# Final-stage truncation of the L1 feed-forward block: adding and subtracting the rounding constant moved from the Vector engine to the Scalar engine

A Trainium2 kernel in raw Bass, reviewed for correctness before it was run.

## The reference

~~~python
import numpy as np
import jax
import jax.numpy as jnp
def _softmax(x, axis=-1):
    return jax.nn.softmax(x, axis=axis)
def _gelu(x):
    return jax.nn.gelu(x, approximate=True)
def _silu(x):
    return jax.nn.silu(x)
def _sigmoid(x):
    return jax.nn.sigmoid(x)
def _layernorm(x, axis=-1, eps=1e-05):
    m = jnp.mean(x, axis=axis, keepdims=True)
    v = jnp.var(x, axis=axis, keepdims=True)
    return (x - m) / jnp.sqrt(v + eps)
def _scatter_add(tgt, idx, src, axis=0):
    return tgt.at[idx].add(src)
def _segment_sum(src, seg, n):
    return jax.ops.segment_sum(src, seg, n)
kernel_name = 'mk_macaron_d2_jaxref_r8_6a3c23'
def setup_inputs(seed: int=0):
    np.random.seed(seed)
    _w = jnp.asarray
    def _L0_attn_setup():
        import jax, jax.numpy as jnp
        import numpy as np
        Q_DIM = 512
        N_HEADS = 32
        HEAD_DIM = 128
        INNER = N_HEADS * HEAD_DIM
        EPS = 1e-06
        def rms_norm(x, w):
            xf = x.astype(jnp.float32)
            var = jnp.mean(xf * xf, axis=-1, keepdims=True)
            return (w.astype(jnp.float32) * xf * jax.lax.rsqrt(var + EPS)).astype(x.dtype)
        key = jax.random.key(seed)
        ks = jax.random.split(key, 12)
        s = 1.0 / np.sqrt(Q_DIM)
        return {'hidden_states': jax.random.normal(ks[0], (2, 256, Q_DIM), dtype=jnp.float32), 'Wq': jax.random.normal(ks[1], (Q_DIM, INNER), dtype=jnp.float32) * s, 'bq': jnp.zeros((INNER,), dtype=jnp.float32), 'Wk': jax.random.normal(ks[2], (Q_DIM, INNER), dtype=jnp.float32) * s, 'bk': jnp.zeros((INNER,), dtype=jnp.float32), 'Wv': jax.random.normal(ks[3], (Q_DIM, INNER), dtype=jnp.float32) * s, 'bv': jnp.zeros((INNER,), dtype=jnp.float32), 'Wo': jax.random.normal(ks[4], (INNER, Q_DIM), dtype=jnp.float32) * s, 'bo': jnp.zeros((Q_DIM,), dtype=jnp.float32), 'gq': jnp.ones((INNER,), dtype=jnp.float32), 'gk': jnp.ones((INNER,), dtype=jnp.float32)}
    _L0_attn_in = _L0_attn_setup()
    def _L0_ffn_setup():
        import jax, jax.numpy as jnp
        import numpy as np
        M = 512
        K = 512
        def _make_2to4_mask(key, shape):
            scores = jax.random.normal(key, shape)
            g = scores.reshape(shape[0], shape[1] // 4, 4)
            rank = jnp.argsort(jnp.argsort(-jnp.abs(g), axis=-1), axis=-1)
            return (rank < 2).reshape(shape).astype(jnp.float32)
        key = jax.random.key(seed)
        k_x, k_w12, k_b12, k_w3, k_b3, k_m = jax.random.split(key, 6)
        x = jax.random.normal(k_x, (4, 256, K), dtype=jnp.float32)
        w12_dense = jax.random.normal(k_w12, (2 * M, K), dtype=jnp.float32) * (1.0 / np.sqrt(K))
        mask12 = _make_2to4_mask(k_m, (2 * M, K))
        w12 = w12_dense * mask12
        b12 = jax.random.normal(k_b12, (2 * M,), dtype=jnp.float32) * 0.01
        w3 = jax.random.normal(k_w3, (M, M), dtype=jnp.float32) * (1.0 / np.sqrt(M))
        b3 = jax.random.normal(k_b3, (M,), dtype=jnp.float32) * 0.01
        return {'x': x, 'w12': w12, 'b12': b12, 'w3': w3, 'b3': b3}
    _L0_ffn_in = _L0_ffn_setup()
    def _L1_attn_setup():
        import jax, jax.numpy as jnp
        import numpy as np
        B, S, HID = (2, 512, 512)
        H, HKV, D = (32, 8, 128)
        G = H // HKV
        EPS = 1e-06
        def _reference_tuple_inner(hidden_states, Wq, bq, Wk, bk, Wv, bv, Wo, M, z):
            b, s, _ = hidden_states.shape
            q = (hidden_states @ Wq.T + bq).reshape(b, s, H, D)
            k = (hidden_states @ Wk.T + bk).reshape(b, s, HKV, D)
            v = (hidden_states @ Wv.T + bv).reshape(b, s, HKV, D)
            sig_q = jax.nn.elu(q) + 1.0
            sig_k = jax.nn.elu(k) + 1.0
            q_sel = sig_q[:, :, ::G, :]
            num = jnp.einsum('bshd,hde->bshe', q_sel, M)
            den = jnp.einsum('bshd,hd->bsh', q_sel, z)[..., None] + EPS
            retrieved = num / den
            out_heads = jnp.repeat(retrieved, G, axis=2)
            output = out_heads.reshape(b, s, H * D) @ Wo.T
            M_new = M + jnp.einsum('bshd,bshe->hde', sig_k, v)
            z_new = z + sig_k.sum(axis=(0, 1))
            return (output, M_new, z_new)
        key = jax.random.key(seed)
        ks = jax.random.split(key, 10)
        s = 0.02
        return {'hidden_states': jax.random.normal(ks[0], (B, S, HID), jnp.float32), 'Wq': jax.random.normal(ks[1], (H * D, HID), jnp.float32) * s, 'bq': jnp.zeros((H * D,), jnp.float32), 'Wk': jax.random.normal(ks[2], (HKV * D, HID), jnp.float32) * s, 'bk': jnp.zeros((HKV * D,), jnp.float32), 'Wv': jax.random.normal(ks[3], (HKV * D, HID), jnp.float32) * s, 'bv': jnp.zeros((HKV * D,), jnp.float32), 'Wo': jax.random.normal(ks[4], (HID, H * D), jnp.float32) * s, 'M': jax.random.normal(ks[5], (HKV, D, D), jnp.float32), 'z': jax.random.uniform(ks[6], (HKV, D), jnp.float32) * 100.0 + 1.0}
    _L1_attn_in = _L1_attn_setup()
    def _L1_ffn_setup():
        import jax, jax.numpy as jnp
        import numpy as np
        HIDDEN = 512
        INTER = 1376
        def _ternary_quantize(w):
            scale = jnp.mean(jnp.abs(w))
            return jnp.clip(jnp.round(w / scale), -1.0, 1.0) * scale
        key = jax.random.key(seed)
        kx, kg, ku, kd = jax.random.split(key, 4)
        x = jax.random.normal(kx, (2, 256, HIDDEN), dtype=jnp.float32)
        w_gate = _ternary_quantize(jax.random.normal(kg, (INTER, HIDDEN), dtype=jnp.float32) * 0.02)
        w_up = _ternary_quantize(jax.random.normal(ku, (INTER, HIDDEN), dtype=jnp.float32) * 0.02)
        w_down = _ternary_quantize(jax.random.normal(kd, (HIDDEN, INTER), dtype=jnp.float32) * 0.02)
        return {'x': x, 'w_gate': w_gate, 'w_up': w_up, 'w_down': w_down}
    _L1_ffn_in = _L1_ffn_setup()
    _d = {'L0_attn_hidden_states': _L0_attn_in['hidden_states'], 'L0_attn_Wq': _L0_attn_in['Wq'], 'L0_attn_bq': _L0_attn_in['bq'], 'L0_attn_Wk': _L0_attn_in['Wk'], 'L0_attn_bk': _L0_attn_in['bk'], 'L0_attn_Wv': _L0_attn_in['Wv'], 'L0_attn_bv': _L0_attn_in['bv'], 'L0_attn_Wo': _L0_attn_in['Wo'], 'L0_attn_bo': _L0_attn_in['bo'], 'L0_attn_gq': _L0_attn_in['gq'], 'L0_attn_gk': _L0_attn_in['gk'], 'L0_ffn_w12': _L0_ffn_in['w12'], 'L0_ffn_b12': _L0_ffn_in['b12'], 'L0_ffn_w3': _L0_ffn_in['w3'], 'L0_ffn_b3': _L0_ffn_in['b3'], 'L1_attn_Wq': _L1_attn_in['Wq'], 'L1_attn_bq': _L1_attn_in['bq'], 'L1_attn_Wk': _L1_attn_in['Wk'], 'L1_attn_bk': _L1_attn_in['bk'], 'L1_attn_Wv': _L1_attn_in['Wv'], 'L1_attn_bv': _L1_attn_in['bv'], 'L1_attn_Wo': _L1_attn_in['Wo'], 'L1_attn_M': _L1_attn_in['M'], 'L1_attn_z': _L1_attn_in['z'], 'L1_ffn_w_gate': _L1_ffn_in['w_gate'], 'L1_ffn_w_up': _L1_ffn_in['w_up'], 'L1_ffn_w_down': _L1_ffn_in['w_down']}
    _x0 = _d['L0_attn_hidden_states']
    _d['L0_attn_hidden_states'] = jax.random.normal(jax.random.fold_in(jax.random.key(seed), 1), (1, 1024, 512), dtype=_x0.dtype)
    del _x0
    return _d
def reference(L0_attn_hidden_states, L0_attn_Wq, L0_attn_bq, L0_attn_Wk, L0_attn_bk, L0_attn_Wv, L0_attn_bv, L0_attn_Wo, L0_attn_bo, L0_attn_gq, L0_attn_gk, L0_ffn_w12, L0_ffn_b12, L0_ffn_w3, L0_ffn_b3, L1_attn_Wq, L1_attn_bq, L1_attn_Wk, L1_attn_bk, L1_attn_Wv, L1_attn_bv, L1_attn_Wo, L1_attn_M, L1_attn_z, L1_ffn_w_gate, L1_ffn_w_up, L1_ffn_w_down):
    def _L0_attn_ref(hidden_states, Wq, bq, Wk, bk, Wv, bv, Wo, bo, gq, gk):
        import jax, jax.numpy as jnp
        import numpy as np
        Q_DIM = 512
        N_HEADS = 32
        HEAD_DIM = 128
        INNER = N_HEADS * HEAD_DIM
        EPS = 1e-06
        def rms_norm(x, w):
            xf = x.astype(jnp.float32)
            var = jnp.mean(xf * xf, axis=-1, keepdims=True)
            return (w.astype(jnp.float32) * xf * jax.lax.rsqrt(var + EPS)).astype(x.dtype)
        B, S, _ = hidden_states.shape
        q = hidden_states @ Wq + bq
        k = hidden_states @ Wk + bk
        v = hidden_states @ Wv + bv
        q = rms_norm(q, gq)
        k = rms_norm(k, gk)
        q = q.reshape(B, S, N_HEADS, HEAD_DIM).transpose(0, 2, 1, 3)
        k = k.reshape(B, S, N_HEADS, HEAD_DIM).transpose(0, 2, 1, 3)
        v = v.reshape(B, S, N_HEADS, HEAD_DIM).transpose(0, 2, 1, 3)
        scale = 1.0 / np.sqrt(HEAD_DIM)
        attn = jnp.einsum('bhqd,bhkd->bhqk', q.astype(jnp.float32), k.astype(jnp.float32)) * scale
        attn = jax.nn.softmax(attn, axis=-1)
        out = jnp.einsum('bhqk,bhkd->bhqd', attn, v.astype(jnp.float32))
        out = out.transpose(0, 2, 1, 3).reshape(B, S, INNER).astype(hidden_states.dtype)
        return out @ Wo + bo
    def _L0_ffn_ref(x, w12, b12, w3, b3):
        import jax, jax.numpy as jnp
        import numpy as np
        M = 512
        K = 512
        def _make_2to4_mask(key, shape):
            scores = jax.random.normal(key, shape)
            g = scores.reshape(shape[0], shape[1] // 4, 4)
            rank = jnp.argsort(jnp.argsort(-jnp.abs(g), axis=-1), axis=-1)
            return (rank < 2).reshape(shape).astype(jnp.float32)
        x12 = jnp.einsum('bsk,mk->bsm', x, w12) + b12
        x1, x2 = jnp.split(x12, 2, axis=-1)
        x4 = jax.nn.silu(x1) * x2
        return jnp.einsum('bsm,nm->bsn', x4, w3) + b3
    def _L1_attn_ref(hidden_states, Wq, bq, Wk, bk, Wv, bv, Wo, M, z):
        import jax, jax.numpy as jnp
        import numpy as np
        B, S, HID = (2, 512, 512)
        H, HKV, D = (32, 8, 128)
        G = H // HKV
        EPS = 1e-06
        def _reference_tuple_inner(hidden_states, Wq, bq, Wk, bk, Wv, bv, Wo, M, z):
            b, s, _ = hidden_states.shape
            q = (hidden_states @ Wq.T + bq).reshape(b, s, H, D)
            k = (hidden_states @ Wk.T + bk).reshape(b, s, HKV, D)
            v = (hidden_states @ Wv.T + bv).reshape(b, s, HKV, D)
            sig_q = jax.nn.elu(q) + 1.0
            sig_k = jax.nn.elu(k) + 1.0
            q_sel = sig_q[:, :, ::G, :]
            num = jnp.einsum('bshd,hde->bshe', q_sel, M)
            den = jnp.einsum('bshd,hd->bsh', q_sel, z)[..., None] + EPS
            retrieved = num / den
            out_heads = jnp.repeat(retrieved, G, axis=2)
            output = out_heads.reshape(b, s, H * D) @ Wo.T
            M_new = M + jnp.einsum('bshd,bshe->hde', sig_k, v)
            z_new = z + sig_k.sum(axis=(0, 1))
            return (output, M_new, z_new)
        return _reference_tuple_inner(hidden_states, Wq, bq, Wk, bk, Wv, bv, Wo, M, z)[0]
    def _L1_ffn_ref(x, w_gate, w_up, w_down):
        import jax, jax.numpy as jnp
        import numpy as np
        HIDDEN = 512
        INTER = 1376
        def _ternary_quantize(w):
            scale = jnp.mean(jnp.abs(w))
            return jnp.clip(jnp.round(w / scale), -1.0, 1.0) * scale
        xf = x.astype(jnp.float32) / 128.0
        gate = jnp.einsum('bsh,ih->bsi', xf, w_gate)
        up = jnp.einsum('bsh,ih->bsi', xf, w_up)
        inter = jax.nn.silu(gate) * up
        inter_q = jnp.trunc(jnp.clip(inter * 128.0, -128.0, 127.0)).astype(jnp.int8)
        down = jnp.einsum('bsi,hi->bsh', inter_q.astype(jnp.float32), w_down)
        out = jnp.trunc(jnp.clip(down * 128.0, -128.0, 127.0)).astype(jnp.int8)
        return out
    x = L0_attn_hidden_states
    x = x + 0.5 * _L0_ffn_ref(_layernorm(x, axis=-1), L0_ffn_w12, L0_ffn_b12, L0_ffn_w3, L0_ffn_b3)
    x = x + _L0_attn_ref(_layernorm(x, axis=-1), L0_attn_Wq, L0_attn_bq, L0_attn_Wk, L0_attn_bk, L0_attn_Wv, L0_attn_bv, L0_attn_Wo, L0_attn_bo, L0_attn_gq, L0_attn_gk)
    x = x + 0.5 * _L0_ffn_ref(_layernorm(x, axis=-1), L0_ffn_w12, L0_ffn_b12, L0_ffn_w3, L0_ffn_b3)
    x = x + 0.5 * _L1_ffn_ref(_layernorm(x, axis=-1), L1_ffn_w_gate, L1_ffn_w_up, L1_ffn_w_down)
    x = x + _L1_attn_ref(_layernorm(x, axis=-1), L1_attn_Wq, L1_attn_bq, L1_attn_Wk, L1_attn_bk, L1_attn_Wv, L1_attn_bv, L1_attn_Wo, L1_attn_M, L1_attn_z)
    x = x + 0.5 * _L1_ffn_ref(_layernorm(x, axis=-1), L1_ffn_w_gate, L1_ffn_w_up, L1_ffn_w_down)
    return x
_drawn_inputs = setup_inputs
def setup_inputs(seed=0):
    import zlib
    import numpy as np
    out = dict(_drawn_inputs(seed))
    spreads = {'L0_attn_bq': (0.0, 0.424),
     'L0_attn_bk': (0.0, 0.8),
     'L0_attn_bv': (0.0, 0.1),
     'L0_attn_bo': (0.0, 0.1),
     'L0_attn_gq': (1.0, 0.584),
     'L0_attn_gk': (1.0, 0.582),
     'L1_attn_bq': (0.0, 2.0),
     'L1_attn_bk': (0.0, 0.1),
     'L1_attn_bv': (0.0, 0.1)}
    factors = {'L0_ffn_b12': 8.0,
     'L0_ffn_b3': 3.872,
     'L1_attn_Wq': 188.672,
     'L1_attn_Wo': 64.0,
     'L1_attn_M': 64.0,
     'L1_attn_z': 200.0}
    for name, (base, spread) in spreads.items():
        noise = np.random.default_rng([zlib.crc32(name.encode()), seed]).standard_normal(out[name].shape)
        drawn = base * np.exp(spread * noise) if base else spread * noise
        out[name] = jnp.asarray(drawn.astype(out[name].dtype))
    for name, factor in factors.items():
        out[name] = (out[name] * factor).astype(out[name].dtype)
    return out
~~~

## The kernel before

This version passed the check below.

Parts that the change does not touch are left out, as marked.

~~~python
from contextlib import ExitStack
import concourse.bass as bass
from concourse import mybir
F32 = mybir.dt.float32
F32R = mybir.dt.float32r
ALU = mybir.AluOpType
ACT = mybir.ActivationFunctionType
AX = mybir.AxisListType
P = 128
TOK = 1024
DM = 512
NT = TOK // P
KB = DM // P
HALF = 512
NH = TOK // HALF
CHUNK = 1024
FIRST = CHUNK // DM
FFN1_BANK = 2
AHEAD = 2
LN_EPS = 1e-5
RMS_EPS = 1e-6
HEADS = 32
HD = 128
INNER = HEADS * HD
GROUP = HALF // HD
NGROUPS = HEADS // GROUP
M0 = 512
MB0 = M0 // P
INTER = 1376
IB = (INTER + P - 1) // P
QSCALE = 128.0
ROUND = float(2 ** 23)
KVH = 8
REP = HEADS // KVH
MZ = HD + 2
HEADW = KB * HD + MZ
RET_EPS = 1e-6
LINE = 64
# ... lines 39 to 44 left out
class Core:
    def __init__(self, nc, ctx):
# ... lines 47 to 49 left out
        self.cols_in = ctx.enter_context(nc.semaphore("cols_in"))
        self.tail_stored = ctx.enter_context(nc.semaphore("tail_stored"))
        self.x = ctx.enter_context(nc.sbuf_tensor("x", [P, NT, DM], F32))
        self.ident = ctx.enter_context(nc.sbuf_tensor("ident", [P, P], F32))
# ... lines 54 to 56 left out
        self.second_raw = ctx.enter_context(nc.sbuf_tensor("second_raw", [P, CHUNK], F32))
        self.ps = [ctx.enter_context(nc.psum_tensor(f"ps{i}", [P, 2 * HALF], F32)) for i in range(4)]
    def open_attention(self, ctx):
        nc = self.nc
        self.rk = ctx.enter_context(nc.sbuf_tensor("rk", [P, TOK], F32))
        self.keys0 = ctx.enter_context(nc.sbuf_tensor("keys0", [P, 2, TOK], F32))
        self.k_raw, self.kn = (self.keys0[:, i, :] for i in range(2))
        self.queries0 = ctx.enter_context(nc.sbuf_tensor("queries0", [P, 2, TOK], F32R))
        self.q0 = tuple(self.queries0[:, i, :] for i in range(2))
        self.v_res = [ctx.enter_context(nc.sbuf_tensor(f"v_res{i}", [P, HALF], F32)) for i in range(2)]
        cols = ctx.enter_context(nc.sbuf_tensor("cols", [P, whole(4 * HEADS + NT + 3 * GROUP)], F32))
        self.cols = {n: cols[:, i * HEADS:(i + 1) * HEADS] for i, n in enumerate(("bq", "bk", "gq", "gk"))}
        self.rq = cols[:, 4 * HEADS:4 * HEADS + NT]
        self.acc = ctx.enter_context(nc.sbuf_tensor("acc", [P, 2, TOK], F32))
        small = ctx.enter_context(nc.sbuf_tensor("softmax", [P, whole(3 * 4 + 2 * NT)], F32))
# ... lines 72 to 75 left out
    def semaphore(self, name):
        s = self.sem_ctx.enter_context(self.nc.semaphore(name))
# ... lines 78 to 97 left out
class Chunk:
    def __init__(self, nc, ctx, name, n=CHUNK, raw=None, pad=0, joined=False):
        self.raw = raw or ctx.enter_context(nc.sbuf_tensor(f"{name}_raw", [P, n], F32))
        if joined:
            self.both = ctx.enter_context(nc.sbuf_tensor(f"{name}_parts", [P, 2 * n], F32R))
            self.hi, self.lo = self.both[:, 0:n], self.both[:, n:2 * n]
            return
        self.hi = ctx.enter_context(nc.sbuf_tensor(f"{name}_hi", [P, max(n, pad)], F32R))
        self.lo = ctx.enter_context(nc.sbuf_tensor(f"{name}_lo", [P, n], F32R))
    def parts(self, c, n=P):
        return self.hi[:, c:c + n], self.lo[:, c:c + n]
class Prefetch:
    early = False
    def __init__(self, core, ctx, tag, following):
# ... lines 112 to 115 left out
        self.s_second = core.semaphore(f"{tag}_second_in")
        self.s_in, self.s_hi, self.s_lo = (core.semaphore(f"{tag}_first_{n}") for n in ("in", "hi", "lo"))
# ... lines 118 to 140 left out
class ValueWeights:
    def __init__(self, core, ctx):
        self.nc = core.nc
        self.raw = ctx.enter_context(self.nc.sbuf_tensor("wv_raw", [P, KB, HALF], F32))
        self.raw_halves = [self.raw[:, 2 * i:2 * i + 2, :] for i in range(2)]
        self.hi, self.lo = (ctx.enter_context(self.nc.sbuf_tensor(f"wv_{n}", [P, KB, HALF], F32R))
                            for n in ("hi", "lo"))
        self.xT = [core.keys0, core.acc]
class ValuePrefetch:
    early = True
    def __init__(self, core, tag, weights, src):
        self.nc, self.weights, self.src = core.nc, weights, src
        self.s_in, self.s_hi, self.s_lo = (core.semaphore(f"{tag}_wv_{n}") for n in ("in", "hi", "lo"))
# ... lines 154 to 162 left out
class LayerNormBuffers:
    def __init__(self, nc, ctx):
        def sb(name, shape, dt=F32):
            return ctx.enter_context(nc.sbuf_tensor(f"ln_{name}", shape, dt))
# ... lines 167 to 175 left out
class LayerNorm:
    STEPS = NT + 3
    def __init__(self, core, ctx, tag, banks, prefetch, ahead, ahead_at=NT, keep=None, sign=1.0):
# ... lines 179 to 183 left out
        def sem(name):
            return core.semaphore(f"{tag}_ln_{name}")
# ... lines 186 to 258 left out
    def centred(self, act, t):
        act.wait_ge(self.s_aggr, t + 1)
        wait(act, self.s_T, t - 1)
        self.nc.scalar.activation(self.xn[:, t % 2, :], self.core.x[:, t, :], ACT.Identity, scale=-1.0,
                                  bias=self.meanvar[:, t, 0:1]).then_inc(self.s_centred, 1)
    def scaled(self, act, t, done=None, n=None):
        act.wait_ge(done or self.s_rstd, n or t + 1)
        act.wait_ge(self.s_centred, t + 1)
        self.nc.scalar.activation(self.xn[:, t % 2, :], self.xn[:, t % 2, :], ACT.Copy,
# ... lines 268 to 327 left out
def setup_block(core, ins, following, ahead):
    nc, ln = core.nc, core.ln
    SIZE = NT // NH
    with ExitStack() as ctx:
        loaded = [core.semaphore(f"setup_loaded{t}") for t in range(NT)]
        made = core.semaphore("setup_made")
        s_stats, s_aggr, s_var, s_sd, s_r0, s_corr, s_rstd = (
            core.semaphore(f"setup_{n}_done") for n in ("stats", "aggr", "var", "sd", "r0", "corr", "rstd"))
        s_xn, s_T, s_hi, s_lo = (core.semaphore(f"setup_{n}") for n in ("xn_done", "transposed", "hi_done", "lo_done"))
        prefetch = Prefetch(core, ctx, "setup", following)
        xn = ctx.enter_context(nc.sbuf_tensor("setup_xn", [P, NT, DM], F32))
# ... lines 339 to 360 left out
        def _(v):
# ... lines 362 to 366 left out
            def variances(i):
                c = batch(i)
                v.wait_ge(s_aggr, SIZE * (i + 1))
                nc.vector.tensor_scalar(ln.var[:, c], ln.meanvar[:, c, 1], LN_EPS, None, ALU.add).then_inc(s_var, 1)
            def roots(i):
                c = batch(i)
# ... lines 373 to 380 left out
                nc.vector.scalar_tensor_tensor(out=ln.rstd[:, c], in0=ln.corr[:, c], scalar=1.5, in1=ln.r0[:, c],
                                               op0=ALU.add, op1=ALU.mult).then_inc(s_rstd, 1)
            def normalise(t):
                v.wait_ge(s_rstd, t // SIZE + 1)
# ... lines 385 to 443 left out
def ffn0_block(core, ins, tag, following, ahead, weights=None):
    nc = core.nc
    x, xT = core.x, core.ln
    with ExitStack() as ctx:
        def sb(name, shape, dt=F32):
            return ctx.enter_context(nc.sbuf_tensor(f"{tag}_{name}", shape, dt))
        def sem(name):
            return core.semaphore(f"{tag}_{name}")
# ... lines 452 to 497 left out
        def _(pool):
# ... lines 499 to 501 left out
            for u, (mb, th) in enumerate(units):
                nc.gpsimd.tensor_tensor(x[:, u, :], x[:, u, :], b3[:], ALU.add).then_inc(biased, 1)
                pool.wait_ge(h_hi_done, u + 1)
                nc.gpsimd.tensor_tensor(h_lo[:, mb, tok(th)], h[:, u % 2, :], h_hi[:, mb, tok(th)], ALU.subtract)\
# ... lines 506 to 513 left out
        def _(v):
# ... lines 515 to 533 left out
            for k in range(ln.STEPS):
                ln.vector_first(v, k)
                if k < NT:
                    v.wait_ge(down_done, k + 1)
                    v.wait_ge(biased, k + 2)
                    nc.vector.scalar_tensor_tensor(out=x[:, k, :], in0=core.bank(4 + k % 2), scalar=0.5,
                                                   in1=x[:, k, :], op0=ALU.mult, op1=ALU.add).then_inc(added, 1)
                    v.wait_ge(added, k + 1)
                ln.vector(v, k)
        @block.scalar
        def _(act):
# ... lines 545 to 553 left out
            for u, (mb, th) in enumerate(units):
# ... lines 555 to 562 left out
                nc.scalar.activation(sig[:, u % 2, :], core.bank(2 * (u % 2)), ACT.Sigmoid,
                                     bias=b12[:, mb:mb + 1]).then_inc(sig_done, 1)
                if th == 0:
                    act.wait_ge(w3_in, 16)
# ... lines 567 to 598 left out
def qkv_block(core, ins, scratch, values):
    nc = core.nc
    with ExitStack() as ctx:
        def sb(name, shape, dt=F32):
            return ctx.enter_context(nc.sbuf_tensor(f"qkv_{name}", shape, dt))
        def sem(name):
            return core.semaphore(f"qkv_{name}")
        QUADS, UNITS, EARLY, WITHIN, BODY = 4, 8, 5, 1, 6
        A11, A12, S1, S2, S3, A22, S4 = range(7)
        C11, C22, C21, C12 = range(4)
        PART = 2 * HD
        AT_SUMS, AT_SPREAD = 2, 4
        VALUE_PARTS = {0: (0, 1), 2: (2, 3)}
        LAST = NGROUPS * QUADS
# ... lines 613 to 699 left out
        A_BANK, SUMS_BANK = core.bank(4), core.bank(2)
        @block.sync
        def _(sp):
# ... lines 703 to 729 left out
            def body(g):
# ... lines 731 to 758 left out
                if is_last(g):
                    for kind in range(4):
                        sp.wait_ge(stored[kind], 16)
                        sp.wait_ge(q_stored[kind], 32)
                    sp.wait_ge(p3_done, LAST)
                    sp.dma_start(core.k_raw, scratch["k"][0]).then_inc(k_in, 16)
                    for part, n in zip(core.q0, ("q_hi", "q_lo")):
# ... lines 766 to 776 left out
        def _(pool):
            def sums_of_weights(g, j, fourth):
# ... lines 779 to 787 left out
                wait(pool, early_lo, c)
                nc.gpsimd.tensor_tensor(s[0], a21, a22, ALU.add).then_inc(s_made, 1)
                nc.gpsimd.tensor_tensor(s[2], a11, a21, ALU.subtract).then_inc(s_made, 1)
                pool.wait_ge(s_made, c * 4 + 1)
                nc.gpsimd.tensor_tensor(s[1], s[0], a11, ALU.subtract).then_inc(s_made, 1)
            def add_square(g, j, kind):
# ... lines 794 to 800 left out
                else:
                    nc.gpsimd.tensor_tensor(part, part, sq[square(0, j, kind) % 4], ALU.add).then_inc(acc_done, 1)
            def add_output_bias(t):
                pool.wait_ge(bo_in, 16)
                nc.gpsimd.tensor_tensor(core.x[:, t, :], core.x[:, t, :], bo, ALU.add).then_inc(bo_added, 1)
            sums_of_weights(0, 0, False)
            sums_of_weights(0, 0, True)
            nc.gpsimd.memset(ones[:], 1.0)
            sums_of_weights(0, 1, False)
            def body(g):
                for j in range(QUADS):
# ... lines 812 to 815 left out
                    add_square(g, j, C11)
                    if j < 2 or (j == 2 and not is_last(g)):
                        sums_of_weights(g + j // 2, (j + 2) % QUADS, False)
                    if j > 0:
# ... lines 820 to 825 left out
                if not is_last(g):
                    sums_of_weights(g + 1, 1, False)
                if is_first(g) or is_last(g):
                    for t in range(2) if is_first(g) else range(2, NT):
                        add_output_bias(t)
            groups(pool, body)
        @block.scalar
        def _(act):
# ... lines 834 to 852 left out
            def shared(g, j, kind):
# ... lines 854 to 860 left out
                nc.scalar.activation(sq[square(0, j, kind) % 4], res[kind][:], ACT.Square).then_inc(sq_done, 1)
            def bias(j, kind):
                return bias_now[j % 2][:, head(j, kind):head(j, kind) + 1]
            def keep_p1(g, j):
                c = g * QUADS + j
                act.wait_ge(p1_done, c + 1)
                wait(act, c_done[C11], c)
                nc.scalar.activation(p1, e_bank(j), ACT.Identity, bias=bias(j, C11)).then_inc(p1_kept, 1)
            def keep_u3(g, j):
                c = g * QUADS + j
                act.wait_ge(p7_done, c + 1)
                wait(act, c_done[C22], c)
                nc.scalar.activation(u3, e_bank(j), ACT.Identity, bias=bias(j, C22)).then_inc(u3_kept, 1)
            def evict21(g, j):
                c = g * QUADS + j
                act.wait_ge(p4_done, c + 1)
                res_free(act, g, j, C21)
                nc.scalar.activation(res[C21][:], e_bank(j), ACT.Identity, bias=bias(j, C21)).then_inc(c_done[C21], 1)
            def split_values(g, k):
                act.wait_ge(v_in, g * 16)
# ... lines 881 to 939 left out
            for t in range(AHEAD):
                c = slice(t, t + 1)
                act.wait_ge(bias_done, t + 1)
                nc.scalar.activation(core.acc[:, t, :], core.ps[t][:], ACT.Exp, bias=core.nbias[:, c],
                                     scale=core.rq[:, c], accum_out=core.sums[:, c])
        @block.vector
        def _(v):
# ... lines 947 to 970 left out
            def evict(g, j, kind, bank, kept):
                res_free(v, g, j, kind)
                nc.vector.tensor_tensor(res[kind][:], bank, kept, ALU.add).then_inc(c_done[kind], 1)
            def evict11(g, j):
                c = g * QUADS + j
# ... lines 976 to 988 left out
            def keep_u2(g, j):
# ... lines 990 to 992 left out
                nc.vector.tensor_scalar(u2[j % 2], e_bank(j), bias_now[j % 2][:, head(j, C12):head(j, C12) + 1], None,
                                        ALU.add).then_inc(u2_kept, 1)
            def split_values(g, k):
                v.wait_ge(v_hi_done, g * KB - KB + k + 1)
                nc.vector.tensor_tensor(values.lo[:, k, :], values.raw[:, k, :], values.hi[:, k, :], ALU.subtract)\
                    .then_inc(v_lo_done, 1)
            def evict_values(g, u):
                if not is_first(g) or u >= FIRST:
                    v.wait_ge(v_done, g * UNITS + u + 1)
                v.wait_ge(bv_in, g * 16 + 16)
                wait(v, v_stored[u % 2], (g * 4 + u // 2) * 16)
                nc.vector.tensor_tensor(v_res[u % 2][:], values_bank(g, u), bv[:], ALU.add).then_inc(v_res_done, 1)
            def factors():
                v.wait_ge(sums_done, 1)
                nc.vector.tensor_scalar(ms, SUMS_BANK[:, 0:2 * NT].rearrange("p (a t) -> p a t", a=2),
                                        1.0 / INNER, RMS_EPS, ALU.mult, ALU.add).then_inc(ms_done, 1)
                v.wait_ge(sd_done, 1)
                nc.vector.reciprocal(r0, sd).then_inc(rs_done, 1)
# ... lines 1011 to 1014 left out
                v.wait_ge(rs_done, 3)
                nc.vector.tensor_scalar(corr, corr, -0.5, 1.5, ALU.mult, ALU.add).then_inc(rs_done, 1)
                v.wait_ge(rs_done, 4)
                nc.vector.tensor_tensor(rs, r0, corr, ALU.mult).then_inc(rs_done, 1)
# ... lines 1019 to 1124 left out
        def _(pe):
# ... lines 1126 to 1150 left out
            def values_unit(g, u):
                s = slice(u * P, (u + 1) * P)
                if u < BODY:
                    wait(pe, v_lo_done, g * KB)
                if not is_first(g) or u >= EARLY:
                    wait(pe, v_res_done, g * UNITS + u - (1 if u < 2 else 2))
                product(nc, values_bank(g, u), [
                    ((xT.hi[:, k, s], xT.lo[:, k, s]), (values.hi[:, k, :], values.lo[:, k, :])) for k in range(KB)])\
                    .then_inc(v_done, FIRST + 1 if is_first(g) and u == FIRST else 1)
            def sums():
                pe.wait_ge(acc_done, LAST * 4)
                for a in range(2):
                    for t in range(NT):
# ... lines 1164 to 1228 left out
def attention_block(core, ins, scratch, following, ahead):
    nc = core.nc
    x = core.x
    T_LAG, PV_LAG, OUT_LAG, WO_LAG = 2, 6, 10, 12
    FIRST_V, FIRST_K = 3, 5
    Y_AT = NT // NH + OUT_LAG - WO_LAG
    BODY = 2 * NT
    STEPS = HEADS * NT
    with ExitStack() as ctx:
        def sb(name, shape, dt=F32):
            return ctx.enter_context(nc.sbuf_tensor(f"at_{name}", shape, dt))
        def sem(name):
            return core.semaphore(f"at_{name}")
# ... lines 1242 to 1269 left out
        T_BANKS, PV_BANK, WO_BANK = core.ps[2], 6, 7
# ... lines 1271 to 1282 left out
        def exists(i, l, lag=0):
            return not isinstance(i, int) or 0 <= BODY * i + l - lag < STEPS
        def made_ahead(i, l):
            return isinstance(i, int) and i == 0 and l < AHEAD
# ... lines 1287 to 1296 left out
        def next_head(i, l):
            h = 2 * i + l // NT + 1
            return h, (l // NT + 1) % 2, not isinstance(h, int) or h < HEADS
        @block.sync
        def _(sp):
            def load(dst, src, h, arrived):
                sp.dma_start(dst, src[bass.ds(h, 1)].rearrange("a p n -> p (a n)")).then_inc(arrived, 16)
            def head(h, hp):
                if not isinstance(h, int) or h >= 1:
                    wait(sp, kn_done, h - 1)
                    load(k_raw[:], scratch["k"], h, k_in)
# ... lines 1308 to 1357 left out
        def _(act):
# ... lines 1359 to 1366 left out
            def step(i, l):
# ... lines 1368 to 1384 left out
                if exists(i, l) and not made_ahead(i, l):
                    act.wait_ge(s_bias, p + 1)
                    wait(act, s_T, 2 * (p - 4) + 2)
                    nc.scalar.activation(probs[l % 4], scores(l)[:], ACT.Exp, bias=nbias[:, l % 4:l % 4 + 1],
                                         scale=rq[:, l % NT:l % NT + 1], accum_out=sums[:, l % 4:l % 4 + 1])\
                        .then_inc(s_exp, count(i, l))
# ... lines 1391 to 1424 left out
        def _(v):
            def step(i, l):
# ... lines 1427 to 1452 left out
                if exists(i, l, WO_LAG):
# ... lines 1454 to 1458 left out
                    nc.vector.scalar_tensor_tensor(out=x[:, tile, :], in0=core.bank(WO_BANK), scalar=rsums[:, c:c + 1],
                                                   in1=x[:, tile, :], op0=ALU.mult, op1=ALU.add)\
                        .then_inc(s_added, 1)
                    if final(i, l) is not None:
# ... lines 1463 to 1538 left out
class Truncation:
    def __init__(self, core, ctx, tag):
        self.nc = nc = core.nc
        def sb(name):
            return ctx.enter_context(nc.sbuf_tensor(f"{tag}_{name}", [P, 2, HALF], F32))
        def sem(name):
            return core.semaphore(f"{tag}_{name}")
        self.clipped, self.mag, self.sign, self.near, self.over = (
            sb(n) for n in ("clipped", "magnitude", "sign", "nearest", "over"))
        self.s_clip, self.s_mag, self.s_sign, self.s_near, self.s_over, self.s_floor, self.s_out = (
            sem(n) for n in ("clip_done", "magnitude_done", "sign_done", "nearest_done", "over_done", "floor_done",
                             "trunc_done"))
# ... lines 1551 to 1554 left out
    def magnitude(self, act, n, scale=1.0):
        s = n % 2
        act.wait_ge(self.s_clip, n + 1)
        wait(act, self.s_out, n - 1)
        self.nc.scalar.activation(self.mag[:, s, :], self.clipped[:, s, :], ACT.Abs, scale=scale)\
            .then_inc(self.s_mag, 1)
        self.nc.scalar.activation(self.sign[:, s, :], self.clipped[:, s, :], ACT.Sign).then_inc(self.s_sign, 1)
    def nearest(self, v, n):
        s = n % 2
        v.wait_ge(self.s_mag, n + 1)
        wait(v, self.s_out, n - 1)
        self.nc.vector.tensor_scalar(self.near[:, s, :], self.mag[:, s, :], ROUND, ROUND, ALU.add, ALU.subtract)\
            .then_inc(self.s_near, 1)
        v.wait_ge(self.s_near, n + 1)
        self.nc.vector.tensor_tensor(self.over[:, s, :], self.near[:, s, :], self.mag[:, s, :], ALU.is_gt)\
            .then_inc(self.s_over, 1)
    def lower(self, engine, eng, n):
        s = n % 2
        eng.wait_ge(self.s_over, n + 1)
        engine.tensor_tensor(self.near[:, s, :], self.near[:, s, :], self.over[:, s, :], ALU.subtract)\
            .then_inc(self.s_floor, 1)
    def signed(self, engine, eng, n, out):
        s = n % 2
        eng.wait_ge(self.s_floor, n + 1)
        eng.wait_ge(self.s_sign, n + 1)
        engine.tensor_tensor(out, self.near[:, s, :], self.sign[:, s, :], ALU.mult).then_inc(self.s_out, 1)
def ffn1_block(core, ins, tag, following=None, ahead=None, out=None):
    nc = core.nc
    x, xT = core.x, core.ln
    with ExitStack() as ctx:
        def sb(name, shape, dt=F32):
            return ctx.enter_context(nc.sbuf_tensor(f"{tag}_{name}", shape, dt))
        def sem(name):
            return core.semaphore(f"{tag}_{name}")
        prefetch = Prefetch(core, ctx, tag, following) if out is None else None
        ln = LayerNorm(core, ctx, tag, (4, 5, 2, 3), prefetch, ahead, sign=-1.0) if out is None else None
        tr = Truncation(core, ctx, tag)
        w = [core.first, Chunk(nc, ctx, f"{tag}_w", raw=core.second_raw)]
        wd = [sb(f"wd{i}", [P, DM]) for i in range(2)]
        wd_hi, wd_lo = sb("wd_hi", [P, IB, DM], F32R), sb("wd_lo", [P, IB, DM], F32R)
        sig = sb("sig", [P, 2, HALF])
        silu = sb("silu", [P, 2, HALF])
        inter = sb("inter", [P, IB, TOK], F32R)
        q8 = sb("q8", [P, 2, HALF])
        w_in = [sem(f"w_in{i}") for i in range(2)]
        wd_in = [sem(f"wd_in{i}") for i in range(2)]
        w_hi_done, w_lo_done, wd_hi_done, wd_lo_done = (
            sem(n) for n in ("w_hi_done", "w_lo_done", "wd_hi_done", "wd_lo_done"))
        up_done, sig_done, silu_done, prod_done = (
            sem(n) for n in ("up_done", "sig_done", "silu_done", "prod_done"))
        down_done, added, stored = sem("down_done"), sem("added"), sem("stored")
        bq_in, last_var, last_corr, last_rstd = (
            sem(n) for n in ("bq_in", "last_var_done", "last_corr_done", "last_rstd_done"))
        block = core.open_block(ctx)
        UP_UNITS = IB * NH
        def up_bank(n, part):
            return core.bank((FFN1_BANK + 2 * n) % 6 + part)
        LAST = NT - 1
        UNITS = NT + 1
        def tile(u):
            return min(u, LAST)
        def cols(u):
            return slice(0, DM) if u < LAST else slice((u - LAST) * DM // 2, (u - LAST + 1) * DM // 2)
        def down_bank(u):
            return core.bank(6 + u % 2)[:, cols(u)]
        def ready(k):
            return [k - 3] if 3 <= k < NT else []
        @block.sync
        def _(sp):
            for b in range(IB):
                if b >= 2:
                    wait(sp, w_lo_done, b - 2)
                    sp.dma_start(w[b % 2].raw[:], ins["wgu"][b]).then_inc(w_in[b % 2], 16)
                wait(sp, wd_lo_done, b - 1)
                sp.dma_start(wd[b % 2][:], ins["wdT"][b]).then_inc(wd_in[b % 2], 16)
            if out is None:
                sp.dma_start(core.ln.spare[:, 0:KVH], ins["bq1T"]).then_inc(bq_in, 16)
                sp.wait_ge(up_done, UP_UNITS - 1)
                sp.wait_ge(w_lo_done, IB - 1)
                prefetch.load(sp)
                sp.wait_ge(bq_in, 16)
            else:
                for u in range(UNITS):
                    t = tile(u)
                    sp.wait_ge(added, u + 1)
                    sp.dma_start(out[t * P:(t + 1) * P, cols(u)], x[:, t, cols(u)]).then_inc(stored, 16)
                sp.wait_ge(stored, 16 * UNITS)
        @block.gpsimd
        def _(pool):
            for b in range(IB):
                pool.wait_ge(wd_hi_done, b + 1)
                nc.gpsimd.tensor_tensor(wd_lo[:, b, :], wd[b % 2][:], wd_hi[:, b, :], ALU.subtract)\
                    .then_inc(wd_lo_done, 1)
            for t in range(LAST if ln else 0):
                ln.variance(pool, t)
                ln.newton(pool, t + 1)
        @block.scalar
        def _(act):
            def w_split(b):
                wait(act, w_in[b % 2], 16 * (b // 2))
                wait(act, up_done, NH * (b - 1) - 1)
                nc.scalar.activation(w[b % 2].hi[:], w[b % 2].raw[:], ACT.Copy).then_inc(w_hi_done, 1)
            for n in range(UP_UNITS + 1):
                if n < UP_UNITS:
                    b, th = n // NH, n % NH
                    if th == 0:
                        if b + 1 < IB:
                            w_split(b + 1)
                        act.wait_ge(wd_in[b % 2], 16 * (b // 2 + 1))
                        nc.scalar.activation(wd_hi[:, b, :], wd[b % 2][:], ACT.Copy).then_inc(wd_hi_done, 1)
                    wait(act, up_done, n)
                    wait(act, silu_done, n - 1)
                    nc.scalar.activation(sig[:, n % 2, :], up_bank(n, 0), ACT.Sigmoid, scale=1.0 / QSCALE)\
                        .then_inc(sig_done, 1)
                if n >= 1:
                    tr.magnitude(act, n - 1)
            if out is None:
                prefetch.high(act)
                nc.scalar.preload_act_table(ACT.Sqrt)
            def magnitude(k):
                n = UP_UNITS + k
                act.wait_ge(down_done, k + 1)
                wait(act, tr.s_out, n - 1)
                nc.scalar.activation(tr.mag[:, n % 2, cols(k)], down_bank(k), ACT.Abs,
                                     scale=QSCALE / 2).then_inc(tr.s_mag, 1)
                nc.scalar.activation(tr.sign[:, n % 2, cols(k)], down_bank(k), ACT.Sign).then_inc(tr.s_sign, 1)
            for k in range(NT):
                magnitude(k)
                if ln and k >= 2:
                    ln.scaled(act, k - 2)
                if ln and k >= 1:
                    ln.root(act, k - 1)
                    ln.centred(act, k - 1)
                    for t in ready(k):
                        ln.high(act, t + 3)
            magnitude(NT)
            if ln:
                ln.scaled(act, LAST - 1)
                act.wait_ge(last_var, 1)
                nc.scalar.activation(ln.sd[:, LAST:NT], ln.var[:, LAST:NT], ACT.Sqrt).then_inc(ln.s_sd, 1)
                ln.centred(act, LAST)
                ln.high(act, LAST + 1)
                ln.scaled(act, LAST, last_rstd, 1)
                ln.high(act, LAST + 2)
                ln.high(act, LAST + 3)
                nc.scalar.preload_act_table(ACT.Exp)
        @block.vector
        def _(v):
            def w_split(b):
                v.wait_ge(w_hi_done, b)
                nc.vector.tensor_tensor(w[b % 2].lo[:], w[b % 2].raw[:], w[b % 2].hi[:], ALU.subtract)\
                    .then_inc(w_lo_done, 1)
            for n in range(UP_UNITS + 1):
                if n < UP_UNITS:
                    b, th = n // NH, n % NH
                    if th == 0 and b + 1 < IB:
                        w_split(b + 1)
                    v.wait_ge(sig_done, n + 1)
                    nc.vector.scalar_tensor_tensor(out=silu[:, n % 2, :], in0=up_bank(n, 0),
                                                   scalar=1.0 / QSCALE, in1=sig[:, n % 2, :],
                                                   op0=ALU.mult, op1=ALU.mult).then_inc(silu_done, 1)
                    v.wait_ge(silu_done, n + 1)
                    wait(v, tr.s_sign, n - 1)
                    nc.vector.tensor_tensor(tr.clipped[:, n % 2, :], up_bank(n, 1),
                                            silu[:, n % 2, :], ALU.mult).then_inc(prod_done, 1)
                    v.wait_ge(prod_done, n + 1)
                    tr.clip(v, n)
                if n >= 1:
                    b, th = (n - 1) // NH, (n - 1) % NH
                    tr.nearest(v, n - 1)
                    tr.lower(nc.vector, v, n - 1)
                    tr.signed(nc.vector, v, n - 1, inter[:, b, th * HALF:(th + 1) * HALF])
            def rounded(k):
                n = UP_UNITS + k
                t, c = tile(k), cols(k)
                mag, near, over, sign = (b[:, n % 2, c] for b in (tr.mag, tr.near, tr.over, tr.sign))
                v.wait_ge(tr.s_mag, n + 1)
                v.wait_ge(tr.s_out, n - 1)
                nc.vector.tensor_scalar(near, mag, ROUND / 2, ROUND / 2, ALU.add, ALU.subtract).then_inc(tr.s_near, 1)
                v.wait_ge(tr.s_near, n + 1)
                nc.vector.tensor_tensor(over, near, mag, ALU.is_gt).then_inc(tr.s_over, 1)
                if ln and k < NT:
                    ln.vector_first(v, k)
                v.wait_ge(tr.s_out, n)
                v.wait_ge(tr.s_over, n + 1)
                nc.vector.scalar_tensor_tensor(out=near, in0=over, scalar=-0.5, in1=near,
                                               op0=ALU.mult, op1=ALU.add).then_inc(tr.s_floor, 1)
                v.wait_ge(tr.s_floor, n + 1)
                v.wait_ge(tr.s_sign, n + 1)
                nc.vector.scalar_tensor_tensor(out=q8[:, k % 2, c], in0=near, scalar=QSCALE / 2, in1=sign,
                                               op0=ALU.min, op1=ALU.mult).then_inc(tr.s_out, 1)
                v.wait_ge(tr.s_out, n + 1)
                nc.vector.scalar_tensor_tensor(out=x[:, t, c], in0=q8[:, k % 2, c], scalar=(QSCALE - 1) / 2,
                                               in1=x[:, t, c], op0=ALU.min, op1=ALU.add).then_inc(added, 1)
            def moments(t):
                v.wait_ge(added, t + 1 if t < LAST else UNITS)
                ln.moments(v, t)
            def last_factor():
                c = slice(LAST, NT)
                nc.vector.tensor_scalar(ln.var[:, c], ln.meanvar[:, c, 1], LN_EPS, None, ALU.add)\
                    .then_inc(last_var, 1)
                ln.low(v, NT - 4)
                ln.vector_first(v, NT)
                v.wait_ge(ln.s_r0, NT)
                nc.vector.tensor_tensor(ln.corr[:, c], ln.var[:, c], ln.r0[:, c], ALU.mult).then_inc(last_corr, 1)
                v.wait_ge(last_corr, 1)
                nc.vector.scalar_tensor_tensor(out=ln.corr[:, c], in0=ln.corr[:, c], scalar=0.5, in1=ln.r0[:, c],
                                               op0=ALU.mult, op1=ALU.mult).then_inc(last_corr, 1)
                v.wait_ge(last_corr, 2)
                nc.vector.scalar_tensor_tensor(out=ln.rstd[:, c], in0=ln.corr[:, c], scalar=-1.5, in1=ln.r0[:, c],
                                               op0=ALU.add, op1=ALU.mult).then_inc(last_rstd, 1)
            for k in range(NT):
                rounded(k)
                if k == LAST:
                    rounded(NT)
                if ln:
                    moments(k)
                    if k == 0:
                        prefetch.low(v, nc.vector)
                    if 3 <= k < LAST:
                        ln.low(v, k - 3)
            if ln:
# ... lines 1777 to 1781 left out
        def _(pe):
            for n in range(1, UP_UNITS):
                b, th = n // NH, n % NH
                s = slice(th * HALF, (th + 1) * HALF)
# ... lines 1786 to 1797 left out
            pe.wait_ge(wd_lo_done, IB - 1)
            pe.wait_ge(tr.s_out, NH * (IB - 2) + 1)
            for k in range(2):
                down(k, range(IB - 1))
            pe.wait_ge(wd_lo_done, IB)
            for k in range(UNITS):
                if k >= 2:
                    pe.wait_ge(tr.s_sign, UP_UNITS + k - 1)
                pe.wait_ge(tr.s_out, NH * (IB - 1) + tile(k) * P // HALF + 1)
                down(k, range(IB - 1 if k < 2 else 0, IB)).then_inc(down_done, 1)
                if ln:
# ... lines 1809 to 1816 left out
def retrieval_block(core, ins, following, ahead):
    nc = core.nc
    x, xT = core.x, core.ln
    with ExitStack() as ctx:
        def sb(name, shape, dt=F32):
            return ctx.enter_context(nc.sbuf_tensor(f"rt_{name}", shape, dt))
        def sem(name):
            return core.semaphore(f"rt_{name}")
        prefetch = Prefetch(core, ctx, "rt", following)
        ln = LayerNorm(core, ctx, "rt", (6, 7), prefetch, ahead)
        RING = 3
        TH = NT // NH
        raws = [core.first.raw, core.second_raw]
        w = [core.first, Chunk(nc, ctx, "rt_w1", whole(HEADW), raw=raws[1])]
        WO_RING = 3
# ... lines 1832 to 1854 left out
        UNITS = KVH * NH
        LAG = 2
# ... lines 1857 to 1876 left out
        def _(pool):
# ... lines 1878 to 1883 left out
            for n in range(UNITS):
# ... lines 1885 to 1889 left out
                pool.wait_ge(wo_in[n % WO_RING], 16 * (n // WO_RING + 1))
                nc.gpsimd.tensor_tensor(two[:, 0, :], two[:, 0, :], two[:, 1, :], ALU.add).then_inc(wo_pairs, 1)
                if th == 1 and h + 2 < KVH:
                    w_low(h + 2)
# ... lines 1894 to 1897 left out
        def _(act):
# ... lines 1899 to 1905 left out
            for n in range(UNITS + LAG + 1):
                if n < UNITS:
# ... lines 1908 to 1910 left out
                    nc.scalar.activation(sig[:, n % 2, :], core.bank(n % 2), ACT.Relu, scale=-1.0,
                                         bias=bq_minus[:, h:h + 1]).then_inc(neg_done, 1)
                    act.wait_ge(neg_done, n + 1)
                    nc.scalar.activation(sig[:, n % 2, :], sig[:, n % 2, :], ACT.Exp, scale=-1.0).then_inc(exp_done, 1)
                    wait(act, sig_done, n - 1)
                    nc.scalar.activation(r[:, n % 2, :], core.bank(n % 2), ACT.Relu, bias=bq[:, h:h + 1])\
                        .then_inc(er_done, 1)
                m = n - LAG - 1
# ... lines 1919 to 1922 left out
                if n < UNITS:
                    act.wait_ge(sig_done, n + 1)
                    wait(act, nd_done, n - 1)
                    nc.scalar.activation(sig_hi[:, n % 2, :], sig[:, n % 2, :], ACT.Copy).then_inc(sig_hi_done, 1)
                if n % NH == 1 and 1 < n < UNITS or n == UNITS:
                    head = n // NH - 1
                    act.wait_ge(wo_summed, head + 1)
# ... lines 1930 to 1936 left out
        def _(v):
            def sum_out(head):
                v.wait_ge(wo_pairs, NH * (head + 1))
                nc.vector.tensor_tensor(wo_sum(head), wo[2 * head % WO_RING][:, 0, :], wo_sum(head),
                                        ALU.add).then_inc(wo_summed, 1)
            def low_result(m):
                v.wait_ge(ret_hi_done, m + 1)
# ... lines 1944 to 1950 left out
            for n in range(UNITS + LAG + 1):
# ... lines 1952 to 1970 left out
                if n < UNITS:
                    v.wait_ge(exp_done, n + 1)
                    v.wait_ge(er_done, n + 1)
                    nc.vector.tensor_tensor(sig[:, n % 2, :], sig[:, n % 2, :], r[:, n % 2, :], ALU.add)\
                        .then_inc(sig_done, 1)
                if n == UNITS:
# ... lines 1977 to 1984 left out
            for k in range(ln.STEPS):
                ln.vector_first(v, k)
                if k < NT:
                    v.wait_ge(y_done, k + 1)
                    nc.vector.tensor_tensor(x[:, k, :], core.bank(k % 2), x[:, k, :], ALU.add)\
                        .then_inc(added, 1)
                    v.wait_ge(added, k + 1)
# ... lines 1992 to 2047 left out
def macaron(nc, ins, out):
    scratch = {n: nc.dram_tensor(f"scratch_{n}", [HEADS, P, TOK], F32).ap() for n in ("k", "q_hi", "q_lo")}
    v = nc.dram_tensor("scratch_v", [HEADS, P, NT, HD], F32).ap()
# ... lines 2051 to 2067 left out
def kernel(**inputs):
# ... lines 2069 to 2104 left out
    ins = {n: nc.dram_tensor(f"in_{n}", v.shape, mybir.dt.from_np(v.dtype), kind="ExternalInput").ap()
           for n, v in arrays.items()}
    out = nc.dram_tensor("out_x", (TOK, DM), F32, kind="ExternalOutput").ap()
# ... lines 2108 to 2111 left out
~~~

## The change

In the L1 feed-forward block that also runs the next layer norm, the Vector engine is the busy engine while the down-projection tiles are truncated. The change moves the round-to-nearest step of the first seven tiles to the Scalar engine, as two `Identity` activations that add and then subtract 2^22 through per-partition bias columns. The Pool engine fills those columns with `memset` when the block starts. The last tile, and the block that stores the output, keep the Vector form.

~~~diff
--- before.py
+++ after.py
@@ -1602,8 +1602,10 @@
             sem(n) for n in ("w_hi_done", "w_lo_done", "wd_hi_done", "wd_lo_done"))
         up_done, sig_done, silu_done, prod_done = (
             sem(n) for n in ("up_done", "sig_done", "silu_done", "prod_done"))
         down_done, added, stored = sem("down_done"), sem("added"), sem("stored")
+        offsets = sb("offsets", [P, 2])
+        offsets_made, raised = sem("offsets_made"), sem("raised")
         bq_in, last_var, last_corr, last_rstd = (
             sem(n) for n in ("bq_in", "last_var_done", "last_corr_done", "last_rstd_done"))
         block = core.open_block(ctx)
         UP_UNITS = IB * NH
@@ -1640,8 +1642,11 @@
                     sp.dma_start(out[t * P:(t + 1) * P, cols(u)], x[:, t, cols(u)]).then_inc(stored, 16)
                 sp.wait_ge(stored, 16 * UNITS)
         @block.gpsimd
         def _(pool):
+            if ln:
+                nc.gpsimd.memset(offsets[:, 0:1], ROUND / 2).then_inc(offsets_made, 1)
+                nc.gpsimd.memset(offsets[:, 1:2], -ROUND / 2).then_inc(offsets_made, 1)
             for b in range(IB):
                 pool.wait_ge(wd_hi_done, b + 1)
                 nc.gpsimd.tensor_tensor(wd_lo[:, b, :], wd[b % 2][:], wd_hi[:, b, :], ALU.subtract)\
                     .then_inc(wd_lo_done, 1)
@@ -1670,14 +1675,25 @@
                     tr.magnitude(act, n - 1)
             if out is None:
                 prefetch.high(act)
                 nc.scalar.preload_act_table(ACT.Sqrt)
+            def near_by_scalar(n):
+                s = n % 2
+                act.wait_ge(offsets_made, 2)
+                act.wait_ge(tr.s_mag, n + 1)
+                nc.scalar.activation(tr.near[:, s, :], tr.mag[:, s, :], ACT.Identity, bias=offsets[:, 0:1])\
+                    .then_inc(raised, 1)
+                act.wait_ge(raised, n - UP_UNITS + 1)
+                nc.scalar.activation(tr.near[:, s, :], tr.near[:, s, :], ACT.Identity, bias=offsets[:, 1:2])\
+                    .then_inc(tr.s_near, 1)
             def magnitude(k):
                 n = UP_UNITS + k
                 act.wait_ge(down_done, k + 1)
                 wait(act, tr.s_out, n - 1)
                 nc.scalar.activation(tr.mag[:, n % 2, cols(k)], down_bank(k), ACT.Abs,
                                      scale=QSCALE / 2).then_inc(tr.s_mag, 1)
+                if ln and k < LAST:
+                    near_by_scalar(n)
                 nc.scalar.activation(tr.sign[:, n % 2, cols(k)], down_bank(k), ACT.Sign).then_inc(tr.s_sign, 1)
             for k in range(NT):
                 magnitude(k)
                 if ln and k >= 2:
@@ -1729,9 +1745,11 @@
                 t, c = tile(k), cols(k)
                 mag, near, over, sign = (b[:, n % 2, c] for b in (tr.mag, tr.near, tr.over, tr.sign))
                 v.wait_ge(tr.s_mag, n + 1)
                 v.wait_ge(tr.s_out, n - 1)
-                nc.vector.tensor_scalar(near, mag, ROUND / 2, ROUND / 2, ALU.add, ALU.subtract).then_inc(tr.s_near, 1)
+                if not ln or k >= LAST:
+                    nc.vector.tensor_scalar(near, mag, ROUND / 2, ROUND / 2, ALU.add, ALU.subtract)\
+                        .then_inc(tr.s_near, 1)
                 v.wait_ge(tr.s_near, n + 1)
                 nc.vector.tensor_tensor(over, near, mag, ALU.is_gt).then_inc(tr.s_over, 1)
                 if ln and k < NT:
                     ln.vector_first(v, k)
~~~

## The check

The check is the build for the chip, then a run in the instruction-level simulator with its race detector on. The run must end, and the outputs must be finite and agree with the reference within bounds. The ways it can end:

A. it passes
B. a data race: two accesses to the same memory (SBUF, PSUM or DRAM) that nothing orders, a PSUM bank conflict among them
C. a semaphore race: a wait that different increments can meet, or an increment or clear that is not ordered with a wait and can change what the wait sees
D. deadlock or hang: instructions wait on each other for ever, whether the build finds the cycle, the simulator stops, or the run times out
E. NaN or inf turns up in an output or on the way
F. wrong values: finite, but they differ from the reference by more than the check allows
G. a read of memory that was never written or still holds another tile's data, or an access out of bounds
H. the build refuses the kernel: no space, an operand or instruction that the hardware rules do not allow, or a check of the builder such as low-precision accumulation
I. the chip stops the program with an error

## The review, before the run

Constants: `IB` = 11, `NH` = 2, `UP_UNITS` = 22, `LAST` = 7. The new path runs for n = 22..28, only where `ln` exists.

**`tr.s_near` (least trust).** Before the change only the Vector engine incremented it. Now Vector gives increments 1..22 through `tr.nearest(v, n - 1)`, Scalar gives the ones for n = 22..28, and Vector gives the last two.
- Vector's wait inside `nearest` for unit 21 is `v.wait_ge(self.s_near, n + 1)`, that is 22. It is meant to be met by Vector's own add/subtract for unit 21.
- Scalar's first increment follows `act.wait_ge(down_done, k + 1)` (1) and `wait(act, tr.s_out, n - 1)` (21).
- `s_out` = 21 is signalled by `signed` of unit 20, which precedes `nearest(21)` in Vector's program.
- `down_done` = 1 needs PE's `tr.s_out` at `NH * (IB - 1) + 0 + 1` = 21, again unit 20 only. Tile 0 reads only the first half of the tokens, so unit 21 is not needed.
- The remaining Scalar waits are `offsets_made`, `s_mag` and `raised`. The visible load conditions behind `prefetch.high` (`up_done`, `w_lo_done`) do not cover `nearest(21)` either.

Nothing visible therefore orders Scalar's increment for n = 22 after Vector's increment for n = 21. With 21 Vector increments done, either one can bring the count to 22. If Scalar's did, `is_gt` for unit 21 could read `near` slot 1 before its write landed. The Trainium skill's VectorE page says the pipeline drain does not make a same-engine read-after-write safe, so this wait matters. In likely timing Vector goes first, because PE and three activations precede Scalar's increment. That is luck of timing, not order. The block elsewhere gives Vector's last-tile work its own `last_var`, `last_corr` and `last_rstd`; `s_near` is not split that way.

**Other end of the handover.** At k = 7 Vector has already waited for 29, so its increments 30 and 31 follow all of Scalar's. This is ordered.

**`tr.near` data.** Slot n % 2 was last used by unit n - 2. `wait(act, tr.s_out, n - 1)` covers that unit's final read. At n = 22 Scalar writes slot 0 while Vector may still use slot 1 for unit 21. The two Scalar passes are separated by `act.wait_ge(raised, n - UP_UNITS + 1)`, which counts 1..7. Safe.

**`tr.mag`.** Scalar waits for its own `s_mag` before reading. The slot is rewritten only after `s_out` of the unit two before. Safe.

**`offsets`.** Two Pool memsets and two increments, and Scalar waits for 2. Without `ln` it is neither written nor read. Safe.

**PSUM.** The down banks are 6 and 7. PE's `pe.wait_ge(tr.s_sign, UP_UNITS + k - 1)` still covers both Scalar reads, since Sign follows Abs. The up banks are 0..5. Safe.

**Deadlock.** Vector's wait for n + 1 needs `magnitude(k)`, which needs `rounded(k - 2)` and `down_done`. `ln.root(k - 1)` comes after `magnitude(k)` on Scalar, and `vector_first(k)` comes after `is_gt` on Vector. No cycle.

**Numerics.** 2^22 has a spacing of 0.5, matching the half-unit scale. The sum is stored as fp32 between the two passes, so it rounds as the two-op `tensor_scalar` did. For k < 7 `cols(k)` is the full width, so the whole-slot access is right.

**Build.** `offsets` adds 8 bytes per partition. The visible buffers come to roughly 200 KiB, so space is close but probably sufficient. A `[P, 1]` bias with `Identity` is already used in `centred`.

Chances: A 20%, B 6%, C 66%, D 2%, E 1%, F 2%, G 1%, H 2%, I 0%.

Forecast: C

## The result

The version failed with a semaphore race.

~~~text
SemaphoreRace: Activation (I-8731) increments semaphore 216:f1a_nearest_done from 22 to 23 and is not ordered after DVE (I-9260)'s wait for it >= 22, which can be met by DVE (I-9258) (incremented it to 22) and also by this update: on hardware the wait may pass after either.
~~~

## The repair

A later version passed the same check. Against the failing version:

~~~diff
--- before.py
+++ after.py
@@ -1598,19 +1598,19 @@
         q8 = sb("q8", [P, 2, HALF])
         w_in = [sem(f"w_in{i}") for i in range(2)]
         wd_in = [sem(f"wd_in{i}") for i in range(2)]
         w_hi_done, w_lo_done, wd_hi_done, wd_lo_done = (
             sem(n) for n in ("w_hi_done", "w_lo_done", "wd_hi_done", "wd_lo_done"))
         up_done, sig_done, silu_done, prod_done = (
             sem(n) for n in ("up_done", "sig_done", "silu_done", "prod_done"))
         down_done, added, stored = sem("down_done"), sem("added"), sem("stored")
         offsets = sb("offsets", [P, 2])
-        offsets_made, raised = sem("offsets_made"), sem("raised")
+        offsets_made, raised, lowered = (sem(n) for n in ("offsets_made", "raised", "lowered"))
         bq_in, last_var, last_corr, last_rstd = (
             sem(n) for n in ("bq_in", "last_var_done", "last_corr_done", "last_rstd_done"))
         block = core.open_block(ctx)
         UP_UNITS = IB * NH
         def up_bank(n, part):
             return core.bank((FFN1_BANK + 2 * n) % 6 + part)
         LAST = NT - 1
         UNITS = NT + 1
         def tile(u):
@@ -1678,19 +1678,19 @@
                 nc.scalar.preload_act_table(ACT.Sqrt)
             def near_by_scalar(n):
                 s = n % 2
                 act.wait_ge(offsets_made, 2)
                 act.wait_ge(tr.s_mag, n + 1)
                 nc.scalar.activation(tr.near[:, s, :], tr.mag[:, s, :], ACT.Identity, bias=offsets[:, 0:1])\
                     .then_inc(raised, 1)
                 act.wait_ge(raised, n - UP_UNITS + 1)
                 nc.scalar.activation(tr.near[:, s, :], tr.near[:, s, :], ACT.Identity, bias=offsets[:, 1:2])\
-                    .then_inc(tr.s_near, 1)
+                    .then_inc(lowered, 1)
             def magnitude(k):
                 n = UP_UNITS + k
                 act.wait_ge(down_done, k + 1)
                 wait(act, tr.s_out, n - 1)
                 nc.scalar.activation(tr.mag[:, n % 2, cols(k)], down_bank(k), ACT.Abs,
                                      scale=QSCALE / 2).then_inc(tr.s_mag, 1)
                 if ln and k < LAST:
                     near_by_scalar(n)
                 nc.scalar.activation(tr.sign[:, n % 2, cols(k)], down_bank(k), ACT.Sign).then_inc(tr.s_sign, 1)
@@ -1740,22 +1740,24 @@
                     tr.nearest(v, n - 1)
                     tr.lower(nc.vector, v, n - 1)
                     tr.signed(nc.vector, v, n - 1, inter[:, b, th * HALF:(th + 1) * HALF])
             def rounded(k):
                 n = UP_UNITS + k
                 t, c = tile(k), cols(k)
                 mag, near, over, sign = (b[:, n % 2, c] for b in (tr.mag, tr.near, tr.over, tr.sign))
                 v.wait_ge(tr.s_mag, n + 1)
                 v.wait_ge(tr.s_out, n - 1)
-                if not ln or k >= LAST:
+                if ln and k < LAST:
+                    v.wait_ge(lowered, k + 1)
+                else:
                     nc.vector.tensor_scalar(near, mag, ROUND / 2, ROUND / 2, ALU.add, ALU.subtract)\
                         .then_inc(tr.s_near, 1)
-                v.wait_ge(tr.s_near, n + 1)
+                    v.wait_ge(tr.s_near, n + 1 - (LAST if ln else 0))
                 nc.vector.tensor_tensor(over, near, mag, ALU.is_gt).then_inc(tr.s_over, 1)
                 if ln and k < NT:
                     ln.vector_first(v, k)
                 v.wait_ge(tr.s_out, n)
                 v.wait_ge(tr.s_over, n + 1)
                 nc.vector.scalar_tensor_tensor(out=near, in0=over, scalar=-0.5, in1=near,
                                                op0=ALU.mult, op1=ALU.add).then_inc(tr.s_floor, 1)
                 v.wait_ge(tr.s_floor, n + 1)
                 v.wait_ge(tr.s_sign, n + 1)
~~~

## Which parts matter

Each of these was run through the same check:

- only the part of the repair at lines 1607 to 1607 (from `offsets_made, raised = sem("offsets_made"), sem("raised")`) of the failing version: failed with a semaphore race, as before
- the repair without its part at lines 1687 to 1687 (from `.then_inc(tr.s_near, 1)`) of the failing version: failed with a semaphore race, as before
- the repair without its part at lines 1749 to 1752 (from `if not ln or k >= LAST:`) of the failing version: deadlocked ("DeadlockException: Deadlock detected! / simulate(): machine quiescent with 28 timeline(s) still parked — deadlock: /   core 0 I-10093: parked on DeviceAcquire { device: Engine { engine: PE, component: WAIT_STAGE }, role: OTHER, parts: DeviceParts { mask: 65535, mode: 0 } }")

## Why

The fault is that two engines now raise `tr.s_near` across a handover that has no order. In the failing version the Vector engine raises it in `tr.nearest`, through `.then_inc(self.s_near, 1)`. The Scalar engine raises the same semaphore at the end of `near_by_scalar`, through `.then_inc(tr.s_near, 1)`.

The numbers are as follows. `UP_UNITS` is 22, so the up loop ends with `tr.nearest(v, n - 1)` for unit 21. There Vector's add/subtract takes the count from 21 to 22, and Vector then runs `v.wait_ge(self.s_near, n + 1)`, which is 22. Scalar's first increment belongs to `magnitude(0)`, with n = 22.

What Scalar waits for reaches no further in Vector's code than `signed` of unit 20:

- `wait(act, tr.s_out, n - 1)` asks for 21, which `signed` of unit 20 supplies. In Vector's code that comes before `nearest` of unit 21.
- `act.wait_ge(down_done, k + 1)` asks for 1. PE gets there through `tr.s_out` at `NH * (IB - 1) + tile(k) * P // HALF + 1`, which is also 21 for k = 0.
- `offsets_made`, `s_mag` and `raised` say nothing of Vector's `nearest` of unit 21.

With the count at 21, either increment could therefore bring it to 22. The simulated run took Vector's first and Scalar's from 22 to 23, which is what the message reports. It names the wait for 22, the DVE increment that met it, and the Activation increment that could also have met it.

Only Scalar's first increment is exposed. For n = 23 it waits for `s_out` of 22, which `signed` of unit 21 signals after Vector's wait for 22. Later increments ask for more.

The repair gives each engine its own counter:

- `.then_inc(lowered, 1)` removes Scalar from `tr.s_near`, so the wait for 22 can be met only by Vector's own write.
- `v.wait_ge(lowered, k + 1)` makes Vector wait for Scalar's second pass on tiles 0 to 6.
- `n + 1 - (LAST if ln else 0)` corrects the last two waits. Vector now makes 24 increments, and n = 29 and 30 wait for 23 and 24.

This is a cure, because each wait now counts only the engine that wrote the data.

The part runs agree. Declaring `lowered` alone changes nothing, and the same kind of race is reported. Without the change at line 1687 Scalar still raises `tr.s_near`, and the race stays. Without lines 1749 to 1752 the kernel deadlocks. There Vector waits at k = 0 for `tr.s_near` of 23 with the count at 22. The only increments left are Vector's own at k = 7 and in `rounded(NT)`, later in its own code, so it waits for itself. The tool line printed for that run shows only a parked PE entry, so this placing of the wait is read from the code.

The `offsets` buffer, its memsets, the `raised` waits and the arithmetic have nothing to do with the failure. No run shows whether a smaller repair would do, such as making Scalar's first increment wait for Vector's unit 21 (not run).

## On a chip

Harm is possible but depends on timing: if Scalar's increment landed first, `is_gt` of unit 21 could follow Vector's own write of `near` with no effective wait. The Trainium skill's VectorE page reports that on trn2 a copy of the tail of a tile the previous Vector op just wrote, with no semaphore between the two, sees stale columns, so some `over` values could be wrong without any error. No chip run is shown, and Scalar has three activations after PE's product before that increment, so Vector is likely to be first.

## The review in hindsight

The review was right, and its forecast of C matches the result down to the numbers. The deciding step was to ask what Scalar's first increment waits for, and to find that `s_out` = 21 and `down_done` = 1 both end at unit 20. From that it concluded: "With 21 Vector increments done, either one can bring the count to 22." The tool names that same wait for 22 and an Activation update.

It also checked the other end of the handover, where Vector's wait for 29 orders its increments 30 and 31. It noted that the block gives other special work its own semaphores, and the repair does the same with `lowered`.

One small gap remains. The review did not say why Scalar's increments for n = 23 to 28 are harmless. `wait(act, tr.s_out, n - 1)` asks for 22 at n = 23, which comes after Vector's wait for 22, so the exposure is a single increment.

## What to carry to other kernels

When work moves from one engine to another, look at every semaphore the old engine raised and ask whether two engines now raise it. At the handover, take the old engine's last wait and the new engine's first increment, and trace the new engine's waits back to see whether they cover that last wait. A counter for each engine lets a wait count that engine's increments alone, but the waits must move together with the increments: here, moving the increment without the waits deadlocked.
